# A change to a kernel

A Trainium2 kernel in Tile for eight cores. Each change is traced through the code before it is run; then its result is given, and at the end why.

## The inputs

From the reference program:

~~~python
kernel_name = 'mk_hybrid_d1_jaxref_r8_ff60ff'
~~~

The reference program's inputs, by name, type and shape, before any split over the cores:

~~~text
L0_attn_a_x: bfloat16 [8, 256, 256]
L0_attn_a_q_a_w: bfloat16 [192, 256]
L0_attn_a_q_b_w: bfloat16 [2048, 192]
L0_attn_a_kv_a_w: bfloat16 [128, 256]
L0_attn_a_kv_b_w: bfloat16 [3072, 64]
L0_attn_a_o_w: bfloat16 [256, 2048]
L0_attn_b_wq: bfloat16 [256, 16, 128]
L0_attn_b_wk: bfloat16 [256, 16, 128]
L0_attn_b_wv: bfloat16 [256, 16, 128]
L0_attn_b_wo: bfloat16 [16, 128, 256]
L0_ffn_Wg: bfloat16 [8, 256, 256]
L0_ffn_Wu: bfloat16 [8, 256, 256]
L0_ffn_Wd: bfloat16 [8, 256, 256]
L0_ffn_Wr: bfloat16 [256, 8]
L0_ffn_temperature: bfloat16 [1]
~~~

## The kernel

This version passes the check below. Lines that stand in the diff are not repeated here, as marked.

~~~python
import numpy as np
import ml_dtypes
from concourse import mybir
import concourse.bass as bass
F = mybir.dt.float32
B = mybir.dt.bfloat16
A = mybir.ActivationFunctionType
O = mybir.AluOpType
X = mybir.AxisListType.X
BF = ml_dtypes.bfloat16
CENTER = 1.0 / np.e
LOWER = 0.5 - np.log(4.0 / 3.0)
def input_shard_spec():
    return {"L0_attn_a_x": (("core_a", "core_b", "hbm"), None, None)}
def _consts():
    ident = np.eye(128, dtype=np.float32)
    perm = np.zeros((128, 384), np.float32)
    for j in range(64):
        perm[j, j] = perm[j, 64 + j] = 1.0
        perm[64 + j, 128 + j] = perm[64 + j, 192 + j] = 1.0
    for i in range(32):
        for base in (256, 320):
            perm[64 + 2 * i + 1, base + 2 * i] = -1.0
            perm[64 + 2 * i, base + 2 * i + 1] = 1.0
    t = np.arange(256, dtype=np.float32)[None, :]
    tha = (1.0 / 10000.0 ** (np.arange(0, 64, 2, dtype=np.float32) / 64)).astype(np.float32)
    anga = tha[(np.arange(128) % 64) // 2][:, None] * t
    thb = np.power(np.float32(10000.0), -np.arange(64, dtype=np.float32) / 64)
    angb = thb[np.arange(128) % 64][:, None] * t
    c0 = np.concatenate([ident, perm], 1).astype(BF)
    c1 = np.concatenate([np.cos(anga), np.sin(anga), np.cos(angb), np.sin(angb), -np.sin(angb)], 1).astype(BF)
    return c0, c1
def kernel(tc, ins, outs):
    nc = tc.nc
    V, S, G, T = nc.vector, nc.scalar, nc.gpsimd, nc.tensor
    out = outs[0]
    c0, c1 = _consts()
# ... lines 38 to 44 stand in the diff
        nc.sync.dma_start(out=x0[:], in_=ins["L0_attn_a_x"][0].rearrange("(t p) e -> p t e", p=128))
        C0 = wp.tile([128, 512], B, name="C0")
        nc.scalar.dma_start(out=C0[:], in_=c0d[:, :])
        kva = wp.tile([128, 256], B, name="kva")
        nc.sync.dma_start(out=kva[:], in_=ins["L0_attn_a_kv_a_w"][:, :])
        qa = wp.tile([96, 2, 256], B, name="qa")
        nc.sync.dma_start(out=qa[:], in_=ins["L0_attn_a_q_a_w"].rearrange("(t p) e -> p t e", p=96))
        qb = wp.tile([128, 16, 192], B, name="qb")
        kvb = ins["L0_attn_a_kv_b_w"].rearrange("(h j) c -> j h c", j=192)
        kvbk = wp.tile([64, 16, 64], B, name="kvbk")
        nc.scalar.dma_start(out=kvbk[:], in_=kvb[0:64])
        qbv = ins["L0_attn_a_q_b_w"].rearrange("(h p) r -> p h r", p=128)
        for g in range(2):
            nc.sync.dma_start(out=qb[:, g * 8:(g + 1) * 8, :], in_=qbv[:, g * 8:(g + 1) * 8, :])
        C1 = wp.tile([128, 5, 256], B, name="C1")
        nc.scalar.dma_start(out=C1[:], in_=c1d[:, :].rearrange("p (a t) -> p a t", a=5))
        kvbv = wp.tile([128, 16, 64], B, name="kvbv")
        nc.sync.dma_start(out=kvbv[:], in_=kvb[64:192])
        ow = wp.tile([128, 2, 2048], B, name="ow")
        nc.sync.dma_start(out=ow[:], in_=ins["L0_attn_a_o_w"].rearrange("(c p) f -> p c f", p=128))
        wr = wp.tile([128, 2, 8], B, name="wr")
        nc.sync.dma_start(out=wr[:], in_=ins["L0_ffn_Wr"].rearrange("(c p) e -> p c e", p=128))
        tmp_t = wp.tile([128, 1], B, name="tmp_t")
        nc.sync.dma_start(out=tmp_t[:], in_=ins["L0_ffn_temperature"][None, :].to_broadcast([128, 1]))
        wg = wp.tile([128, 2, 8, 256], B, name="wg")
        wu = wp.tile([128, 2, 8, 256], B, name="wu")
        wd = wp.tile([128, 2, 8, 256], B, name="wd")
        for e0 in (0, 4):
            for wt, nm in ((wg, "L0_ffn_Wg"), (wu, "L0_ffn_Wu"), (wd, "L0_ffn_Wd")):
                for c in range(2):
                    nc.sync.dma_start(out=wt[:, c, e0:e0 + 4, :],
                                      in_=ins[nm][e0:e0 + 4].rearrange("e (c p) f -> c p e f", p=128)[c])
        wq = wp.tile([128, 2, 16, 128], B, name="wq")
        wk_ = wp.tile([128, 2, 16, 128], B, name="wk")
        wv = wp.tile([128, 2, 2048], B, name="wv")
        wo = wp.tile([128, 16, 256], B, name="wo")
        nc.sync.dma_start(out=wq[:], in_=ins["L0_attn_b_wq"].rearrange("(c p) h d -> p c h d", p=128))
        nc.sync.dma_start(out=wk_[:], in_=ins["L0_attn_b_wk"].rearrange("(c p) h d -> p c h d", p=128))
        nc.sync.dma_start(out=wv[:], in_=ins["L0_attn_b_wv"].rearrange("(c p) h d -> p c (h d)", p=128))
        nc.sync.dma_start(out=wo[:], in_=ins["L0_attn_b_wo"].rearrange("h p m -> p h m"))
        ident = C0[:, 0:128]
# ... lines 86 to 99 stand in the diff
                eng = "sv"[ncopy[0] % 2]
                ncopy[0] += 1
            if eng == "s":
# ... lines 103 to 125 stand in the diff
            for t in range(2):
                T.transpose(pt[:, c, t * 96:(t + 1) * 96], qa[:, t, c * 128:(c + 1) * 128], ident[0:96, 0:96])
        copy(qaT[:, :, 0:192], pt[:, :, 0:192])
        copy(qaT[:, :, 192:256], pt[:, :, 128:192])
        kw = wp.tile([128, 2, 384], B, name="kw")
        for c in range(2):
            pk = ps([128, 384])
            T.matmul(pk[:], lhsT=kva[:, c * 128:(c + 1) * 128], rhs=perm, start=True, stop=True)
            copy(kw[:, c, :], pk[:])
        w2c = wp.tile([128, 16, 64], B, name="w2c")
        w2r = wp.tile([128, 16, 64], B, name="w2r")
        w2b = wp.tile([128, 16, 64], B, name="w2b")
        for g in range(2):
            pa, pb, pc, pd = ps([128, 8, 64]), ps([128, 8, 64]), ps([128, 8, 64]), ps([128, 8, 64])
            for j in range(8):
                h = g * 8 + j
                T.matmul(pa[:, j, :], lhsT=qb[0:64, h, 0:128], rhs=kvbk[:, h, :], start=True, stop=True)
                T.matmul(pb[:, j, :], lhsT=qb[64:128, h, 0:128], rhs=ident[64:128, 64:128], start=True, stop=True)
            for j in range(8):
                h = g * 8 + j
                T.matmul(pc[0:64, j, :], lhsT=qb[0:64, h, 128:192], rhs=kvbk[:, h, :], start=True, stop=True)
                T.matmul(pd[64:128, j, :], lhsT=qb[64:128, h, 128:192], rhs=ident[64:128, 64:128], start=True, stop=True)
            sl = slice(g * 8, g * 8 + 8)
            copy(w2c[:, sl, :], pa[:])
            copy(w2r[:, sl, :], pb[:])
            copy(w2b[0:64, sl, :], pc[0:64])
# ... lines 152 to 390 stand in the diff
~~~

## The check

Each version is built for the chip and then run in the instruction-level simulator with its race detector on. The run must end, and the outputs must be finite and agree with the reference within bounds. A version can fail by a data race, a semaphore race, a deadlock, NaN or inf, wrong values, a read of memory that it has not written, or a refusal by the build. The simulator fills memory that was never written with NaN and refuses most reads of bytes that still belong to an earlier tile. Tile gives a tile its slot at its first write; tiles of one tag take their slots in the order in which the code first writes them, while other ready work may be reordered; a deadlock over slots is found when the kernel is built.

## Change 1, to the kernel above

~~~diff
--- before.py
+++ after.py
@@ -38,7 +38,7 @@
     c0d = nc.inline_tensor(c0, name="const_perm")
     c1d = nc.inline_tensor(c1, name="const_rope")
     with tc.sbuf_pool(name="wts", bufs=1) as wp, tc.sbuf_pool(name="acts", bufs=1) as ap_, \
-            tc.sbuf_pool(name="work", bufs=6) as wk, tc.sbuf_pool(name="work2", bufs=2) as w2p, tc.psum_pool(name="ps", bufs=8) as pp:
+            tc.sbuf_pool(name="work", bufs=4) as wk, tc.sbuf_pool(name="work2", bufs=2) as w2p, tc.sbuf_pool(name="small", bufs=4) as sm, tc.psum_pool(name="ps", bufs=8) as pp:
         def ps(shape, dt=F):
             return pp.tile(shape, dt, tag="ps", name="ps")
         x0 = ap_.tile([128, 2, 256], B, name="x0")
@@ -86,14 +86,24 @@
         perm = C0[:, 128:512]
         cosa, sina, cosb = C1[:, 0, :], C1[:, 1, :], C1[:, 2, :]
         sinpm = C1[:, 3:5, :]
+        wr32 = wp.tile([128, 2, 8], F, name="wr32")
+        V.tensor_copy(wr32[:], wr[:])
+        id32 = wp.tile([128, 128], F, name="id32")
+        V.tensor_copy(id32[:], ident)
+        m8c = []
+        for i_ in range(2):
+            m8c.append(wp.tile([128, 8], F, name=f"m8c{i_}"))
+            V.memset(m8c[i_][:], -2.0)
+        cbias = wp.tile([128, 1], F, name="cbias")
+        V.memset(cbias[:], 0.5 - CENTER)
         mhalf = wp.tile([128, 2], F, name="mhalf")
         V.memset(mhalf[:], -0.5)
-        ebase = wp.tile([128, 2, 8], F, name="ebase")
-        V.memset(ebase[:], float(np.e))
         rtmp = wp.tile([128, 1], F, name="rtmp")
         V.reciprocal(rtmp[:], tmp_t[:])
         hrtmp = wp.tile([128, 1], F, name="hrtmp")
         V.tensor_scalar(hrtmp[:], rtmp[:], 0.5, None, op0=O.mult)
+        msched = tc.manual_schedule(engines={mybir.EngineType.PE})
+        msched.__enter__()
         ncopy = [0]
         def copy(o, i, eng=None):
             if eng is None:
@@ -103,23 +113,26 @@
                 S.copy(o, i)
             else:
                 V.tensor_copy(o, i)
-        def ln_T(x):
-            xn = w2p.tile([128, 2, 256], B, name="xn", tag="xn")
-            st = wk.tile([128, 2, 6], F, name="st", tag="st")
-            mv = wk.tile([128, 2, 2], F, name="mv", tag="mv")
-            rs = wk.tile([128, 2], F, name="rs", tag="rs")
-            xnT = w2p.tile([128, 2, 256], B, name="xnT", tag="xnT")
-            pt = ps([128, 2, 256], B)
-            for t in range(2):
-                V.bn_stats(st[:, t, :], x[:, t, :])
-                V.bn_aggr(mv[:, t, :], st[:, t, :])
-                G.tensor_scalar(rs[:, t:t + 1], mv[:, t, 1:2], 1e-5, None, op0=O.add)
-                G.tensor_tensor(rs[:, t:t + 1], rs[:, t:t + 1], mhalf[:, 0:1], op=O.pow)
-                V.tensor_scalar(xn[:, t, :], x[:, t, :], mv[:, t, 0:1], rs[:, t:t + 1], op0=O.subtract, op1=O.mult)
-                for c in range(2):
-                    T.transpose(pt[:, c, t * 128:(t + 1) * 128], xn[:, t, c * 128:(c + 1) * 128], ident)
-            V.tensor_copy(xnT[:], pt[:])
-            return xnT
+        def bc(ap, n):
+            return ap.unsqueeze(1).to_broadcast([128, n, ap.shape[-1]])
+        def ln(xt, dt, tag):
+            st = sm.tile([128, 6], F, name="st", tag="st")
+            mv = sm.tile([128, 2], F, name="mv", tag="mv")
+            rs = sm.tile([128, 1], F, name="rs", tag="rs")
+            xn = w2p.tile([128, 256], dt, name="xn", tag=tag)
+            V.bn_stats(st[:], xt)
+            V.bn_aggr(mv[:], st[:])
+            V.tensor_scalar(rs[:], mv[:, 1:2], 1e-5, None, op0=O.add)
+            G.tensor_tensor(rs[:], rs[:], mhalf[:, 0:1], op=O.pow)
+            V.tensor_scalar(xn[:], xt, mv[:, 0:1], rs[:], op0=O.subtract, op1=O.mult)
+            return xn
+        def lnT(xn, xnT, x32=None):
+            pt = ps([128, 2, 128], xn.dtype)
+            for c in range(2):
+                T.transpose(pt[:, c, :], xn[:, c * 128:(c + 1) * 128], ident if x32 is None else id32[:])
+            S.copy(xnT, pt[:])
+            if x32 is not None:
+                V.tensor_copy(x32, pt[:])
         qaT = wp.tile([128, 2, 256], B, name="qaT")
         pt = ps([128, 2, 256], B)
         for c in range(2):
@@ -152,239 +165,308 @@
             copy(w2b[64:128, sl, :], pd[64:128])
         owT = wp.tile([128, 16, 256], B, name="owT")
         wvo = wp.tile([128, 8, 256], B, name="wvo")
-        def prep_wvo():
-            for g in range(4):
-                po = ps([128, 4, 256], B)
-                for j in range(4):
-                    h = g * 4 + j
-                    for c in range(2):
-                        T.transpose(po[:, j, c * 128:(c + 1) * 128], ow[:, c, h * 128:(h + 1) * 128], ident)
-                copy(owT[:, g * 4:(g + 1) * 4, :], po[:])
-            for g in range(4):
-                pw = ps([128, 2, 256])
-                for j in range(2):
-                    h = 4 * g + 2 * j
-                    T.matmul(pw[0:64, j, :], lhsT=kvbv[:, h, :], rhs=owT[:, h, :], start=True, stop=True)
-                    T.matmul(pw[64:128, j, :], lhsT=kvbv[:, h + 1, :], rhs=owT[:, h + 1, :], start=True, stop=True)
-                copy(wvo[:, 2 * g:2 * g + 2, :], pw[:])
-        def attn_a(x, xo):
-            xnT = ln_T(x)
-            kc = ap_.tile([128, 256], B, name="kc")
-            k1 = ap_.tile([128, 256], B, name="k1")
-            k2 = ap_.tile([128, 256], B, name="k2")
-            cv = ap_.tile([128, 2, 65], B, name="cv")
-            pkk = ps([128, 2, 256])
-            pkc = ps([128, 512])
-            for m in range(2):
+        def prep_owT(g):
+            po = ps([128, 4, 256], B)
+            for j in range(4):
+                h = g * 4 + j
                 for c in range(2):
-                    T.matmul(pkk[:, m, :], lhsT=kw[:, c, (m + 1) * 128:(m + 2) * 128], rhs=xnT[:, c, :], start=c == 0, stop=c == 1)
-            for c in range(2):
-                T.matmul(pkc[:, 0:256], lhsT=kw[:, c, 0:128], rhs=xnT[:, c, :], start=c == 0, stop=c == 1)
-            for t in range(2):
-                for c in range(2):
-                    T.matmul(pkc[:, 256 + t * 64:256 + (t + 1) * 64], lhsT=xnT[:, c, t * 128:(t + 1) * 128], rhs=kw[:, c, 0:64], start=c == 0, stop=c == 1)
-            xq = ap_.tile([128, 2, 256], B, name="xq")
-            pq = ps([128, 2, 256])
-            for m in range(2):
-                for c in range(2):
-                    T.matmul(pq[:, m, :], lhsT=qaT[:, c, m * 128:(m + 1) * 128], rhs=xnT[:, c, :], start=c == 0, stop=c == 1)
-            S.copy(xq[:], pq[:])
-            S.copy(kc[:], pkc[:, 0:256])
-            S.copy(cv[:, :, 0:64], pkc[:, 256:384].rearrange("p (t c) -> p t c", t=2))
-            G.memset(cv[:, :, 64:65], 1.0)
-            kt_ = w2p.tile([128, 4, 256], B, name="kt", tag="kt")
-            V.tensor_tensor(kt_[:, 0:2, :], pkk[:], cosa.unsqueeze(1).to_broadcast([128, 2, 256]), op=O.mult)
-            V.tensor_tensor(kt_[:, 2:4, :], pkk[:], sina.unsqueeze(1).to_broadcast([128, 2, 256]), op=O.mult)
-            V.tensor_tensor(k1[:], kt_[:, 0, :], kt_[:, 3, :], op=O.add)
-            V.tensor_tensor(k2[:], kt_[:, 2, :], kt_[:, 1, :], op=O.subtract)
-            on = ap_.tile([128, 2, 16, 64], B, name="on_a", tag="on")
-            oT = ap_.tile([128, 8, 256], B, name="oT_a", tag="oT")
-            den = ap_.tile([128, 2, 16], F, name="den_a")
-            for i in range(4):
-                pc, pr = ps([128, 2, 256]), ps([128, 2, 256])
-                for j in range(2):
-                    p = 2 * i + j
-                    T.matmul(pc[:, j, :], lhsT=w2c[:, 2 * p:2 * p + 2, :], rhs=xq[:, 0, :], start=True, stop=False)
-                    T.matmul(pr[:, j, :], lhsT=w2r[:, 2 * p:2 * p + 2, :], rhs=xq[:, 0, :], start=True, stop=False)
-                    T.matmul(pc[:, j, :], lhsT=w2b[0:64, 2 * p:2 * p + 2, :], rhs=xq[0:64, 1, :], start=False, stop=True)
-                    T.matmul(pr[:, j, :], lhsT=w2b[64:128, 2 * p:2 * p + 2, :], rhs=xq[64:128, 1, :], start=False, stop=True)
-                qc = wk.tile([128, 2, 256], B, name="qc", tag="t1")
-                q1 = wk.tile([128, 2, 256], B, name="q1", tag="t2")
-                q2 = wk.tile([128, 2, 256], B, name="q2", tag="t3")
-                S.copy(qc[:], pc[:])
-                V.tensor_tensor(q1[:], pr[:], cosa.unsqueeze(1).to_broadcast([128, 2, 256]), op=O.mult)
-                V.tensor_tensor(q2[:], pr[:], sina.unsqueeze(1).to_broadcast([128, 2, 256]), op=O.mult)
-                for j in range(2):
-                    p = 2 * i + j
-                    sc = [ps([128, 2, 256]), ps([128, 2, 256])]
-                    pt = [wk.tile([128, 2, 256], B, name="pta", tag="t4") for _ in range(2)]
-                    for k in range(2):
-                        for n, (kk, qq) in enumerate(((kc, qc), (k1, q1), (k2, q2))):
-                            for h in range(2):
-                                r = slice(64 * h, 64 * h + 64)
-                                T.matmul(sc[h][:, k, :], lhsT=kk[r, k * 128:(k + 1) * 128], rhs=qq[r, j, :], start=n == 0, stop=n == 2)
-                    po = ps([128, 2, 2, 65])
+                    T.transpose(po[:, j, c * 128:(c + 1) * 128], ow[:, c, h * 128:(h + 1) * 128], ident)
+            V.tensor_copy(owT[:, g * 4:(g + 1) * 4, :], po[:])
+        def prep_wvo(g):
+            pw = ps([128, 2, 256])
+            for j in range(2):
+                h = 4 * g + 2 * j
+                T.matmul(pw[0:64, j, :], lhsT=kvbv[:, h, :], rhs=owT[:, h, :], start=True, stop=True)
+                T.matmul(pw[64:128, j, :], lhsT=kvbv[:, h + 1, :], rhs=owT[:, h + 1, :], start=True, stop=True)
+            V.tensor_copy(wvo[:, 2 * g:2 * g + 2, :], pw[:])
+        def route(x32, t):
+            z = ps([128, 8])
+            for c in range(2):
+                T.matmul(z[:], lhsT=x32[:, c, :], rhs=wr32[:, c, :], start=c == 0, stop=c == 1)
+            def tl(nm, n=8):
+                return sm.tile([128, n], F, name=nm, tag="r_" + nm)
+            th, nd, m1, w0, mx, mr, fb, se, w = [tl(n) for n in ("th", "nd", "m1", "w0", "mx", "mr", "fb", "se", "w")]
+            tt = tl("tt", 16)
+            ws, ne, S1 = [tl(n, 1) for n in ("ws", "ne", "S1")]
+            S.activation(th[:], z[:], A.Tanh, scale=hrtmp[:])
+            S.activation(nd[:], th[:], A.Abs, scale=0.5, bias=cbias[:])
+            S.activation(tt[:, 0:8], nd[:], A.Tanh, scale=5.0)
+            S.activation(tt[:, 8:16], nd[:], A.Tanh, scale=0.5 / 0.3)
+            V.tensor_scalar(m1[:], th[:], 2.0 * LOWER - 1.0, None, op0=O.is_ge)
+            V.scalar_tensor_tensor(m1[:], th[:], 0.0, m1[:], op0=O.is_le, op1=O.mult)
+            V.tensor_scalar(tt[:], tt[:], 1.0, 0.5, op0=O.add, op1=O.mult)
+            V.reciprocal(tt[:], tt[:])
+            V.scalar_tensor_tensor(w0[:], tt[:, 0:8], 1.0, m1[:], op0=O.subtract, op1=O.mult, accum_out=ws[:])
+            V.max(mx[:], tt[:, 8:16])
+            V.tensor_copy(m8c[t][:, 0:2], mx[:, 0:2])
+            V.match_replace(out=mr[:], in_to_replace=m8c[t][:], in_values=tt[:, 8:16], imm_value=1.0)
+            V.tensor_tensor(fb[:], tt[:, 8:16], mr[:], op=O.subtract)
+            V.tensor_scalar(ne[:], ws[:], 1e-8, None, op0=O.is_lt)
+            V.scalar_tensor_tensor(se[:], fb[:], ne[:], w0[:], op0=O.mult, op1=O.add, accum_out=S1[:])
+            V.tensor_scalar(S1[:], S1[:], 1e-8, None, op0=O.max)
+            V.reciprocal(S1[:], S1[:])
+            V.tensor_scalar(w[:], se[:], S1[:], None, op0=O.mult)
+            return w
+        def ffn_pre(xt, t):
+            xn = ln(xt, F, "xn32")
+            xnT = w2p.tile([128, 2, 128], B, name="xnT", tag="xnTf")
+            x32 = w2p.tile([128, 2, 128], F, name="x32", tag="x32")
+            def pe():
+                lnT(xn, xnT[:], x32[:])
+                return xnT, route(x32, t)
+            return pe
+        def ffn(pre, xs, xo, mid):
+            N, LAG = 16, 3
+            st = {}
+            hs = {}
+            acc = [None, None]
+            for n in range(N + LAG):
+                mid(n)
+                if n < N:
+                    t, e = divmod(n, 8)
+                    if e == 0:
+                        st[t] = pre[t]()
+                    xnT, w = st[t]
+                    pg = ps([128, 2, 2, 128])
+                    for i, wt in enumerate((wg, wu)):
+                        for f in range(2):
+                            for c in range(2):
+                                T.matmul(pg[:, i, f, :], lhsT=wt[:, c, e, f * 128:(f + 1) * 128], rhs=xnT[:, c, :], start=c == 0, stop=c == 1)
+                    sg = wk.tile([128, 2, 128], B, name="sg", tag="t1")
+                    hT = wk.tile([128, 2, 128], B, name="hT", tag="t2")
+                    S.activation(sg[:], pg[:, 0], A.Silu)
+                    V.tensor_tensor(hT[:], pg[:, 1], sg[:], op=O.mult)
+                    hs[n] = hT
+                if n >= LAG:
+                    m = n - LAG
+                    t, e = divmod(m, 8)
+                    hT, w = hs.pop(m), st[t][1]
+                    po = ps([128, 256])
+                    for f in range(2):
+                        T.matmul(po[:], lhsT=hT[:, f, :], rhs=wd[:, f, e, :], start=f == 0, stop=f == 1)
+                    src = xs[t] if e == 0 else acc[t][:]
+                    acc[t] = xo[t] if e == 7 else w2p.tile([128, 256], F, name="acc", tag=f"acc{t}")
+                    if e % 2 == 1:
+                        V.scalar_tensor_tensor(acc[t][:], po[:], w[:, e:e + 1], src, op0=O.mult, op1=O.add)
+                    else:
+                        es = w2p.tile([128, 256], F, name="es", tag="es")
+                        S.activation(es[:], po[:], A.Copy, scale=w[:, e:e + 1])
+                        G.tensor_tensor(acc[t][:], es[:], src, op=O.add)
+        x0f = x0
+        xnTa = ap_.tile([128, 2, 256], B, name="xnTa")
+        for t in range(2):
+            xn = ln(x0[:, t, :], B, "xnb")
+            lnT(xn, xnTa[:, :, t * 128:(t + 1) * 128])
+        kc = ap_.tile([128, 256], B, name="kc")
+        k1 = ap_.tile([128, 256], B, name="k1")
+        k2 = ap_.tile([128, 256], B, name="k2")
+        cv = ap_.tile([128, 2, 65], B, name="cv")
+        G.memset(cv[:, :, 64:65], 1.0)
+        pq = ps([128, 2, 256])
+        for m in range(2):
+            for c in range(2):
+                T.matmul(pq[:, m, :], lhsT=qaT[:, c, m * 128:(m + 1) * 128], rhs=xnTa[:, c, :], start=c == 0, stop=c == 1)
+        pkk = ps([128, 2, 256])
+        pkc = ps([128, 512])
+        for m in range(2):
+            for c in range(2):
+                T.matmul(pkk[:, m, :], lhsT=kw[:, c, (m + 1) * 128:(m + 2) * 128], rhs=xnTa[:, c, :], start=c == 0, stop=c == 1)
+        for c in range(2):
+            T.matmul(pkc[:, 0:256], lhsT=kw[:, c, 0:128], rhs=xnTa[:, c, :], start=c == 0, stop=c == 1)
+        for t in range(2):
+            for c in range(2):
+                T.matmul(pkc[:, 256 + t * 64:256 + (t + 1) * 64], lhsT=xnTa[:, c, t * 128:(t + 1) * 128], rhs=kw[:, c, 0:64], start=c == 0, stop=c == 1)
+        xq = ap_.tile([128, 2, 256], B, name="xq")
+        S.copy(xq[:], pq[:])
+        kt_ = ap_.tile([128, 4, 256], B, name="kt", tag="kt")
+        V.tensor_tensor(kt_[:, 0:2, :], pkk[:], bc(cosa, 2), op=O.mult)
+        V.tensor_tensor(kt_[:, 2:4, :], pkk[:], bc(sina, 2), op=O.mult)
+        S.copy(kc[:], pkc[:, 0:256])
+        S.copy(cv[:, :, 0:64], pkc[:, 256:384].rearrange("p (t c) -> p t c", t=2))
+        V.tensor_tensor(k1[:], kt_[:, 0, :], kt_[:, 3, :], op=O.add)
+        V.tensor_tensor(k2[:], kt_[:, 2, :], kt_[:, 1, :], op=O.subtract)
+        pta = [ap_.tile([128, 2, 256], B, name=f"pta{h}", tag=f"pt{h}") for h in range(16)]
+        on = [ap_.tile([128, 16, 64], B, name=f"ona{t}", tag=f"on{t}") for t in range(2)]
+        oTa = [ap_.tile([128, 8, 128], B, name=f"oTa{t}", tag=f"oT{t}") for t in range(2)]
+        denA = ap_.tile([128, 2, 16], F, name="denA")
+        qs = {}
+        def a_q(p):
+            pc, pr = ps([128, 256]), ps([128, 256])
+            T.matmul(pc[:], lhsT=w2c[:, 2 * p:2 * p + 2, :], rhs=xq[:, 0, :], start=True, stop=False)
+            T.matmul(pr[:], lhsT=w2r[:, 2 * p:2 * p + 2, :], rhs=xq[:, 0, :], start=True, stop=False)
+            T.matmul(pc[:], lhsT=w2b[0:64, 2 * p:2 * p + 2, :], rhs=xq[0:64, 1, :], start=False, stop=True)
+            T.matmul(pr[:], lhsT=w2b[64:128, 2 * p:2 * p + 2, :], rhs=xq[64:128, 1, :], start=False, stop=True)
+            qc = wk.tile([128, 256], B, name="qc", tag="t1")
+            q1 = wk.tile([128, 256], B, name="q1", tag="t2")
+            q2 = wk.tile([128, 256], B, name="q2", tag="t3")
+            S.copy(qc[:], pc[:])
+            V.tensor_tensor(q1[:], pr[:], cosa, op=O.mult)
+            V.tensor_tensor(q2[:], pr[:], sina, op=O.mult)
+            qs[p] = (qc, q1, q2)
+        def a_s(p):
+            sc = [ps([128, 2, 256]), ps([128, 2, 256])]
+            for k in range(2):
+                for n, (kk, qq) in enumerate(zip((kc, k1, k2), qs[p])):
                     for h in range(2):
-                        S.activation(pt[h][:], sc[h][:], A.Exp)
-                        for t in range(2):
-                            for k in range(2):
-                                T.matmul(po[:, t, h, :], lhsT=pt[h][:, k, t * 128:(t + 1) * 128], rhs=cv[:, k, :], start=k == 0, stop=k == 1)
-                    rc = wk.tile([128, 2, 2], F, name="rc", tag="rc")
-                    V.tensor_copy(den[:, :, 2 * p:2 * p + 2], po[:, :, :, 64])
-                    V.reciprocal(rc[:], po[:, :, :, 64])
-                    for t in range(2):
-                        V.tensor_tensor(on[:, t, 2 * p:2 * p + 2, :], po[:, t, :, 0:64], rc[:, t, :].unsqueeze(2).to_broadcast([128, 2, 64]), op=O.mult)
-            for g in range(2):
-                pt = ps([128, 4, 256], B)
-                for j in range(4):
-                    p = 4 * g + j
-                    for t in range(2):
-                        T.transpose(pt[:, j, t * 128:(t + 1) * 128], on[:, t, 2 * p:2 * p + 2, :], ident)
-                copy(oT[:, 4 * g:4 * g + 4, :], pt[:], "s")
-            for t in range(2):
-                po = ps([128, 256])
-                for p in range(8):
-                    T.matmul(po[:], lhsT=oT[:, p, t * 128:(t + 1) * 128], rhs=wvo[:, p, :], start=p == 0, stop=p == 7)
-                V.tensor_tensor(xo[:, t, :], po[:], x[:, t, :], op=O.add)
-        def route(xnT):
-            z = ps([128, 2, 8])
-            for t in range(2):
-                for c in range(2):
-                    T.matmul(z[:, t, :], lhsT=xnT[:, c, t * 128:(t + 1) * 128], rhs=wr[:, c, :], start=c == 0, stop=c == 1)
-            def tl(nm, shape=(128, 2, 8)):
-                return wk.tile(list(shape), F, name=nm, tag="r_" + nm)
-            inh, nd, e1, w, fb, m8, mr, t1 = [tl(n) for n in ("inh", "nd", "e1", "w", "fb", "m8", "mr", "t1")]
-            ws, ne, rr = [tl(n, (128, 2, 1)) for n in ("ws", "ne", "rr")]
-            S.activation(inh[:], z[:], A.Tanh, scale=hrtmp[:])
-            V.tensor_scalar(inh[:], inh[:], 0.5, 0.5, op0=O.mult, op1=O.add)
-            V.tensor_scalar(nd[:], inh[:], CENTER, None, op0=O.subtract)
-            V.scalar_tensor_tensor(nd[:], nd[:], -1.0, nd[:], op0=O.mult, op1=O.max)
-            G.tensor_scalar(e1[:], nd[:], -10.0, None, op0=O.mult)
-            G.tensor_tensor(e1[:], ebase[:], e1[:], op=O.pow)
-            G.tensor_scalar(fb[:], nd[:], -1.0 / 0.3, None, op0=O.mult)
-            G.tensor_tensor(fb[:], ebase[:], fb[:], op=O.pow)
-            V.tensor_scalar(w[:], inh[:], LOWER, None, op0=O.is_ge)
-            V.scalar_tensor_tensor(w[:], inh[:], 0.5, w[:], op0=O.is_le, op1=O.mult)
-            V.tensor_tensor(w[:], w[:], e1[:], op=O.mult)
-            V.reduce_sum(ws[:], w[:], axis=X)
-            V.tensor_scalar(ne[:], ws[:], 1e-8, None, op0=O.is_lt)
-            for t in range(2):
-                V.max(m8[:, t, :], fb[:, t, :])
-            V.memset(m8[:, :, 2:8], -2.0)
-            for t in range(2):
-                V.match_replace(out=mr[:, t, :], in_to_replace=m8[:, t, :], in_values=fb[:, t, :], imm_value=0.0)
-            V.tensor_tensor(fb[:], fb[:], mr[:], op=O.subtract)
-            V.reduce_sum(rr[:], fb[:], axis=X)
-            V.tensor_scalar(rr[:], rr[:], 1e-8, None, op0=O.max)
-            V.reciprocal(rr[:], rr[:])
-            V.tensor_tensor(rr[:], rr[:], ne[:], op=O.mult)
-            V.tensor_tensor(fb[:], fb[:], rr[:].to_broadcast([128, 2, 8]), op=O.mult)
-            V.tensor_tensor(w[:], w[:], fb[:], op=O.add)
-            V.reduce_sum(ws[:], w[:], axis=X)
-            V.tensor_scalar(ws[:], ws[:], 1e-8, None, op0=O.max)
-            V.reciprocal(ws[:], ws[:])
-            V.tensor_tensor(w[:], w[:], ws[:].to_broadcast([128, 2, 8]), op=O.mult)
-            return w
-        def ffn(x, xo):
-            xnT = ln_T(x)
-            w = route(xnT)
-            acc = x
-            for e in range(8):
-                pg, pu = ps([128, 2, 256]), ps([128, 2, 256])
-                for wt, p_ in ((wg, pg), (wu, pu)):
-                    for f in range(2):
-                        for c in range(2):
-                            T.matmul(p_[:, f, :], lhsT=wt[:, c, e, f * 128:(f + 1) * 128], rhs=xnT[:, c, :], start=c == 0, stop=c == 1)
-                sg = wk.tile([128, 2, 256], B, name="sg", tag="t1")
-                hT = wk.tile([128, 2, 256], B, name="hT", tag="t2")
-                S.activation(sg[:], pg[:], A.Silu)
-                V.tensor_tensor(hT[:], pu[:], sg[:], op=O.mult)
-                po = ps([128, 2, 256])
-                na = xo if e == 7 else w2p.tile([128, 2, 256], F, name="acc", tag="acc")
-                for t in range(2):
-                    for f in range(2):
-                        T.matmul(po[:, t, :], lhsT=hT[:, f, t * 128:(t + 1) * 128], rhs=wd[:, f, e, :], start=f == 0, stop=f == 1)
-                for t in range(2):
-                    V.scalar_tensor_tensor(na[:, t, :], po[:, t, :], w[:, t, e:e + 1], acc[:, t, :], op0=O.mult, op1=O.add)
-                acc = na
-        def attn_b(x, xo):
-            xnT = ln_T(x)
-            vs = ap_.tile([128, 2, 16, 129], B, name="vs")
-            G.memset(vs[:, :, :, 128:129], 1.0)
-            on = ap_.tile([128, 2, 16, 128], B, name="on_b", tag="on")
-            oT = ap_.tile([128, 16, 256], B, name="oT_b", tag="oT")
-            den = ap_.tile([128, 2, 16], F, name="den_b")
-            def rope(wt, p):
-                pe = ps([128, 2, 256])
+                        r = slice(64 * h, 64 * h + 64)
+                        T.matmul(sc[h][:, k, :], lhsT=kk[r, k * 128:(k + 1) * 128], rhs=qq[r, :], start=n == 0, stop=n == 2)
+            for h in range(2):
+                S.activation(pta[2 * p + h][:], sc[h][:], A.Exp)
+        def a_av(t, h0, nh):
+            po = ps([128, nh, 65])
+            for j in range(nh):
+                for k in range(2):
+                    T.matmul(po[:, j, :], lhsT=pta[h0 + j][:, k, t * 128:(t + 1) * 128], rhs=cv[:, k, :], start=k == 0, stop=k == 1)
+            rc = sm.tile([128, 4], F, name="rc", tag="rc")
+            V.tensor_copy(denA[:, t, h0:h0 + nh], po[:, :, 64])
+            V.reciprocal(rc[:, 0:nh], po[:, :, 64])
+            V.tensor_tensor(on[t][:, h0:h0 + nh, :], po[:, :, 0:64], rc[:, 0:nh].unsqueeze(2).to_broadcast([128, nh, 64]), op=O.mult)
+        def a_T(t):
+            pt = ps([128, 8, 128], B)
+            for p in range(8):
+                T.transpose(pt[:, p, :], on[t][:, 2 * p:2 * p + 2, :], ident)
+            S.copy(oTa[t][:], pt[:])
+        def a_o(t, xin, xo):
+            po = ps([128, 256])
+            for p in range(8):
+                T.matmul(po[:], lhsT=oTa[t][:, p, :], rhs=wvo[:, p, :], start=p == 0, stop=p == 7)
+            V.tensor_tensor(xo[:], po[:], xin, op=O.add)
+        def xt(nm, dt=F):
+            return [ap_.tile([128, 256], dt, name=f"{nm}_{t}") for t in range(2)]
+        x1, x2, x3, mine = xt("x1"), xt("x2"), xt("x3"), xt("mine", B)
+        a_q(0)
+        for p in range(8):
+            if p < 7:
+                a_q(p + 1)
+            a_s(p)
+            if 1 <= p <= 4:
+                prep_owT(p - 1)
+            if 4 <= p <= 7:
+                prep_wvo(p - 4)
+            if p % 2 == 1 and p >= 3:
+                a_av(0, 2 * (p - 3), 4)
+        a_av(0, 12, 4)
+        a_av(1, 0, 4)
+        a_T(0)
+        a_o(0, x0[:, 0, :], x1[0])
+        pre = [ffn_pre(x1[0][:], 0)]
+        for g in range(1, 4):
+            a_av(1, 4 * g, 4)
+        a_T(1)
+        a_o(1, x0[:, 1, :], x1[1])
+        pre.append(ffn_pre(x1[1][:], 1))
+        xnb = {}
+        def mid1(n):
+            if n == 13:
+                xnb[0] = ln(x2[0][:], B, "xnb")
+        ffn(pre, [x1[0][:], x1[1][:]], x2, mid1)
+        vs = [ap_.tile([128, 16, 129], B, name=f"vs{t}") for t in range(2)]
+        for t in range(2):
+            G.memset(vs[t][:, :, 128:129], 1.0)
+        onb = [ap_.tile([128, 16, 128], B, name=f"onb{t}", tag=f"on{t}") for t in range(2)]
+        oTb = [ap_.tile([128, 16, 128], B, name=f"oTb{t}", tag=f"oT{t}") for t in range(2)]
+        denB = ap_.tile([128, 2, 16], F, name="denB")
+        qk = [ap_.tile([128, 2, 2, 256], B, name=f"qk{p}") for p in range(8)]
+        ptb = [ap_.tile([128, 384], B, name=f"ptb{h}", tag=f"pt{h}") for h in range(16)]
+        xnTb = [ap_.tile([128, 2, 128], B, name=f"xnTb{t}") for t in range(2)]
+        def b_qk(p, t, pool_add):
+            ts = slice(t * 128, (t + 1) * 128)
+            pe = ps([128, 2, 2, 128])
+            for i, wt in enumerate((wq, wk_)):
                 for eo in range(2):
                     for c in range(2):
                         for h in range(2):
-                            T.matmul(pe[64 * h:64 * h + 64, eo, :], lhsT=wt[:, c, 2 * p + h, eo * 64:(eo + 1) * 64], rhs=xnT[:, c, :], start=c == 0, stop=c == 1)
-                qe = wk.tile([128, 2, 256], B, name="qe", tag="t1")
-                ca = wk.tile([128, 2, 256], B, name="ca", tag="t2")
-                sb_ = wk.tile([128, 2, 256], B, name="sb_", tag="t3")
-                qo = wk.tile([128, 2, 256], B, name="qo", tag="t4")
-                S.copy(qe[:], pe[:])
-                V.tensor_tensor(ca[:], qe[:], cosb.unsqueeze(1).to_broadcast([128, 2, 256]), op=O.mult)
-                V.tensor_tensor(sb_[:], qe[:], sinpm, op=O.mult)
-                V.tensor_tensor(qo[:, 0, :], ca[:, 0, :], sb_[:, 1, :], op=O.add)
-                V.tensor_tensor(qo[:, 1, :], ca[:, 1, :], sb_[:, 0, :], op=O.add)
-                return qo
-            for p in range(8):
-                q = rope(wq, p)
-                k = rope(wk_, p)
-                t, g = p // 4, p % 4
-                pv = ps([128, 512])
-                for c in range(2):
-                    T.matmul(pv[:], lhsT=xnT[:, c, t * 128:(t + 1) * 128], rhs=wv[:, c, g * 512:(g + 1) * 512], start=c == 0, stop=c == 1)
-                S.copy(vs[:, t, 4 * g:4 * g + 4, 0:128], pv[:].rearrange("p (h d) -> p h d", h=4))
-                sc = [ps([128, 384]), ps([128, 384])]
-                for kt, (oc, qs) in enumerate(((slice(0, 256), slice(0, 256)), (slice(256, 384), slice(128, 256)))):
-                    for eo in range(2):
-                        for h in range(2):
-                            r = slice(64 * h, 64 * h + 64)
-                            T.matmul(sc[h][:, oc], lhsT=k[r, eo, kt * 128:(kt + 1) * 128], rhs=q[r, eo, qs], start=eo == 0, stop=eo == 1)
-                for h in range(2):
-                    hh = 2 * p + h
-                    pt = ap_.tile([128, 384], B, name=f"ptb{hh}")
-                    S.activation(pt[:], sc[h][:], A.Exp, scale=1.0 / 128.0)
-                    dg = pt[:].rearrange("p (a b) -> p a b", b=128)[:, 0:3:2, :]
-                    G.affine_select(dg, dg, pattern=[[0, 2], [1, 128]], compare_op=O.is_ge, fill=0.0, base=0, channel_multiplier=-1)
-                    pts.append(pt)
-            for hh in range(16):
-                pt = pts[hh]
-                po = ps([128, 2, 129])
-                T.matmul(po[:, 0, :], lhsT=pt[:, 0:128], rhs=vs[:, 0, hh, :], start=True, stop=True)
-                T.matmul(po[:, 1, :], lhsT=pt[:, 128:256], rhs=vs[:, 0, hh, :], start=True, stop=False)
-                T.matmul(po[:, 1, :], lhsT=pt[:, 256:384], rhs=vs[:, 1, hh, :], start=False, stop=True)
-                V.tensor_copy(den[:, :, hh], po[:, :, 128])
-                rc = wk.tile([128, 2], F, name="rcb", tag="rcb")
-                V.reciprocal(rc[:], po[:, :, 128])
-                V.tensor_tensor(on[:, :, hh, :], po[:, :, 0:128], rc[:].unsqueeze(2).to_broadcast([128, 2, 128]), op=O.mult)
-                if hh % 4 == 3:
-                    pT = ps([128, 4, 256], B)
-                    for j in range(4):
-                        for t in range(2):
-                            T.transpose(pT[:, j, t * 128:(t + 1) * 128], on[:, t, hh - 3 + j, :], ident)
-                    copy(oT[:, hh - 3:hh + 1, :], pT[:], "s")
+                            T.matmul(pe[64 * h:64 * h + 64, i, eo, :], lhsT=wt[:, c, 2 * p + h, eo * 64:(eo + 1) * 64], rhs=xnTb[t][:, c, :], start=c == 0, stop=c == 1)
+            qe = wk.tile([128, 4, 128], B, name="qe", tag="t1")
+            ca = wk.tile([128, 2, 2, 128], B, name="ca", tag="t2")
+            sb_ = wk.tile([128, 2, 2, 128], B, name="sb_", tag="t3")
+            S.copy(qe[:], pe[:].rearrange("p a b t -> p (a b) t"))
+            V.tensor_tensor(ca[:].rearrange("p a b t -> p (a b) t"), qe[:], bc(cosb[:, ts], 4), op=O.mult)
+            V.tensor_tensor(sb_[:], qe[:].rearrange("p (a b) t -> p a b t", a=2), sinpm[:, :, ts].unsqueeze(1).to_broadcast([128, 2, 2, 128]), op=O.mult)
+            en = G if pool_add else V
+            for eo in range(2):
+                en.tensor_tensor(qk[p][:, :, eo, ts], ca[:, :, eo, :], sb_[:, :, 1 - eo, :], op=O.add)
+        def b_v(t, g, eng):
+            pv = ps([128, 512])
+            for c in range(2):
+                T.matmul(pv[:], lhsT=xnTb[t][:, c, :], rhs=wv[:, c, g * 512:(g + 1) * 512], start=c == 0, stop=c == 1)
+            copy(vs[t][:, 4 * g:4 * g + 4, 0:128], pv[:].rearrange("p (h d) -> p h d", h=4), eng)
+        def b_s(p):
+            sc = [ps([128, 384]), ps([128, 384])]
+            for kt, (oc, qs_) in enumerate(((slice(0, 256), slice(0, 256)), (slice(256, 384), slice(128, 256)))):
+                for eo in range(2):
+                    for h in range(2):
+                        r = slice(64 * h, 64 * h + 64)
+                        T.matmul(sc[h][:, oc], lhsT=qk[p][r, 1, eo, kt * 128:(kt + 1) * 128], rhs=qk[p][r, 0, eo, qs_], start=eo == 0, stop=eo == 1)
+            for h in range(2):
+                pt = ptb[2 * p + h]
+                S.activation(pt[:], sc[h][:], A.Exp, scale=1.0 / 128.0)
+                dg = pt[:].rearrange("p (a b) -> p a b", b=128)[:, 0:3:2, :]
+                G.affine_select(dg, dg, pattern=[[0, 2], [1, 128]], compare_op=O.is_ge, fill=0.0, base=0, channel_multiplier=-1)
+        def b_av(t, h0, nh):
+            po = ps([128, nh, 129])
+            for j in range(nh):
+                pt = ptb[h0 + j]
+                if t == 0:
+                    T.matmul(po[:, j, :], lhsT=pt[:, 0:128], rhs=vs[0][:, h0 + j, :], start=True, stop=True)
+                else:
+                    T.matmul(po[:, j, :], lhsT=pt[:, 128:256], rhs=vs[0][:, h0 + j, :], start=True, stop=False)
+                    T.matmul(po[:, j, :], lhsT=pt[:, 256:384], rhs=vs[1][:, h0 + j, :], start=False, stop=True)
+            rc = sm.tile([128, 4], F, name="rc", tag="rc")
+            V.tensor_copy(denB[:, t, h0:h0 + nh], po[:, :, 128])
+            V.reciprocal(rc[:, 0:nh], po[:, :, 128])
+            V.tensor_tensor(onb[t][:, h0:h0 + nh, :], po[:, :, 0:128], rc[:, 0:nh].unsqueeze(2).to_broadcast([128, nh, 128]), op=O.mult)
+        def b_T(t, g):
+            pT = ps([128, 8, 128], B)
+            for j in range(8):
+                T.transpose(pT[:, j, :], onb[t][:, 8 * g + j, :], ident)
+            S.copy(oTb[t][:, 8 * g:8 * g + 8, :], pT[:])
+        def b_o(t):
+            po = ps([128, 256])
+            for h in range(16):
+                T.matmul(po[:], lhsT=oTb[t][:, h, :], rhs=wo[:, h, :], start=h == 0, stop=h == 15)
+            V.tensor_tensor(x3[t][:], po[:], x2[t][:], op=O.add)
+        lnT(xnb[0], xnTb[0][:])
+        xnb[1] = ln(x2[1][:], B, "xnb")
+        for p in range(8):
+            b_qk(p, 0, p % 2 == 1)
+            if p % 2 == 1:
+                b_v(0, p // 2, "s")
+        lnT(xnb[1], xnTb[1][:])
+        avd = 0
+        for p in range(8 + 3):
+            if p < 8:
+                b_qk(p, 1, p % 2 == 1)
+            if 2 <= p < 10:
+                b_s(p - 2)
+            if p < 8 and p % 2 == 1:
+                b_v(1, p // 2, "v")
+            while avd + 3 <= 2 * (p - 3) and avd < 15:
+                b_av(0, avd, 3)
+                avd += 3
+        b_av(0, 12, 3)
+        b_av(0, 15, 1)
+        b_av(1, 0, 3)
+        b_T(0, 0)
+        b_T(0, 1)
+        b_av(1, 3, 3)
+        b_av(1, 6, 3)
+        b_o(0)
+        pre = [ffn_pre(x3[0][:], 0)]
+        b_av(1, 9, 3)
+        b_av(1, 12, 3)
+        b_av(1, 15, 1)
+        b_T(1, 0)
+        b_T(1, 1)
+        b_o(1)
+        pre.append(ffn_pre(x3[1][:], 1))
+        ffn(pre, [x3[0][:], x3[1][:]], mine, lambda n: None)
+        msched.__exit__(None, None, None)
+        every = ap_.tile([128, 2, 8, 256], B, name="every")
+        with tc.collective(replica_groups=[list(range(8))], shared_outs=[every[:]], sems=2) as cc:
             for t in range(2):
-                po = ps([128, 256])
-                for h in range(16):
-                    T.matmul(po[:], lhsT=oT[:, h, t * 128:(t + 1) * 128], rhs=wo[:, h, :], start=h == 0, stop=h == 15)
-                V.tensor_tensor(xo[:, t, :], po[:], x[:, t, :], op=O.add)
-        pts = []
-        prep_wvo()
-        x1 = ap_.tile([128, 2, 256], F, name="x1")
-        x2 = ap_.tile([128, 2, 256], F, name="x2")
-        x3 = ap_.tile([128, 2, 256], F, name="x3")
-        mine = ap_.tile([128, 2, 256], B, name="mine")
-        attn_a(x0, x1)
-        ffn(x1, x2)
-        attn_b(x2, x3)
-        ffn(x3, mine)
-        every = ap_.tile([128, 8, 512], B, name="every")
-        with tc.collective(replica_groups=[list(range(8))], shared_outs=[every[:]], sems=1) as cc:
-            (recv,) = cc.sems
-            cc.remote_dma_broadcast_einops(every[:], mine[:].rearrange("p t e -> p (t e)"), remote_sem=recv, repeat="R p f -> S p R f")
-            cc.wait_inc(recv, 16, acquire=[every[:]])
-        nc.sync.dma_start(out=out.rearrange("r (t p) e -> p r t e", p=128), in_=every[:].rearrange("p r (t e) -> p r t e", t=2))
+                cc.remote_dma_broadcast_einops(every[:, t], mine[t][:], remote_sem=cc.sems[t], repeat="R p f -> S p R f")
+            for t in range(2):
+                cc.wait_inc(cc.sems[t], 16, acquire=[every[:, t]])
+        for t in range(2):
+            nc.sync.dma_start(out=out.rearrange("r (t p) e -> t p r e", p=128)[t], in_=every[:, t])
~~~

### Trace

1. The hunks, in order.
- Pools: `work` goes from 6 to 4 bufs, and a pool `small` (4 bufs) is new. PSUM stays at 8 one-bank slots of tag `ps`.
- Constants: `wr32`, `id32`, `m8c0/1` and `cbias` are added, `ebase` is removed, and a `manual_schedule` on PE is entered.
- `ln_T` splits into `ln` and `lnT`.
- Attention A, `route`, `ffn` and attention B are rewritten per token half, with tags `pt{h}`, `on{t}`, `oT{t}`, `t1` to `t3`, `acc{t}`, `es`, `xnb`, `xn32`, `xnTf`, `x32`.
- The collective becomes two broadcasts on two semaphores, and the output two DMAs.

2. Is there SBUF space? Bytes per partition, rounded to 32.
- `wts`: loads up to `wr` and `tmp_t` 23616; `wg/wu/wd` 24576; `wq/wk/wv/wo` 32768; `wr32`, `id32`, `m8c`, `cbias`, `mhalf`, `rtmp`, `hrtmp` 768; `qaT` 1024; `kw` 1536; `w2*` 6144; `owT` 8192; `wvo` 4096. Sum 102720.
- `acts`: `x0`, `xnTa`, `kc/k1/k2`, `cv`, `xq`, `kt` 6944; `pt{h}` 16×1024 = 16384; `on` 8192; `oT` 8192; `denA/B` 256; `x1..x3` 6144; `mine` 1024; `vs` 8256; `qk` 16384; `xnTb` 1024; `every` 8192. Sum 80992.
- `work`: 3 tags × 1024 × 4 = 12288. `work2`: 6144 × 2 = 12288.
- `small`: 576 × 4 = 2304.
- Total 210592. The Trainium skill gives about 208 KiB usable, 212992 bytes, so about 2400 are left. The fit is narrow but holds.

3. Can four `t2` slots deadlock in `ffn`? `LAG` is 3. At n=3 the live tiles are `hT` 0, 1, 2 and the new 3, exactly four. The same trip then runs m=0, whose matmuls read `hT` 0, so n=4 finds a slot. At n=15 tiles 12 to 15 are live and m=12 drains one; n=16 to 18 allocate none. `sg` dies in its own trip. `t1` to `t3` in attention A hold at most pairs p and p+1. Four slots suffice.

4. Does PE in program order meet a slot held by a later instruction? Each `ps` tile is evacuated right after its matmuls, or after those of the few tiles opened with it. The most open at once is four (`pa,pb,pc,pd`), against 8. `xn32` is written by `pre[0]` and `pre[1]`: two slots, consumed at n=0 and n=8. The second FFN comes after both reads. `r_w` needs two live of four. `xnb[0]` taken at n=13 is read by `lnT(xnb[0], ...)` before `xnb[1]` exists. No cycle appears.

5. Is `x2[0]` written before `mid1(13)` reads it? Half 0 ends at m=7, that is n=10: `acc[t] = xo[t] if e == 7`. It is written three trips earlier.

6. Are the attention A heads covered? `a_av(0, 2 * (p - 3), 4)` runs at p=3, 5, 7 with h0=0, 4, 8, then 12. At p=3, `pta` 0 to 3 came from p=0, 1. Half 1 takes 0, 4, 8, 12. `prep_owT` runs g=0..3 at p=1..4; `prep_wvo` runs g=0..3 at p=4..7. At p=4 group 0 of `owT` was already written at p=1. `a_o` comes after all of them.

7. Is attention B covered? `avd` moves to 3 at p=5, 6 at p=6, 9 at p=8 and 12 at p=9; at p=10, 15 <= 14 is false. Then `b_av(0, 12, 3)` and `b_av(0, 15, 1)` finish heads 12 to 15. Half 1 takes 0, 3, 6, 9, 12, 15. `b_s(p-2)` follows `b_qk(p-2, 1)`, so both halves of `qk` exist. `vs[0]` is filled in the first loop, `vs[1]` by p=7, and the ones column by `G.memset`. All bytes have writers.

8. PSUM sizes and groups. `pg` and `pe` are 2048 bytes, `po` in `b_av` 1548, `pT` 2048 in bf16: one bank each. Could a `start` destroy an open sum? In `b_qk`, h=0 and h=1 are open together on partitions 0-63 and 64-127. The skill's PSUM page clears bits only in the written quadrants, so they are independent. In `a_s` the two row halves target separate banks, and k=0 is complete before k=1 starts. In `b_av` each j closes before the next.

9. Do ScalarE and VectorE collide on a bank? `lnT` has `S.copy(xnT, pt[:])` then `V.tensor_copy(x32, pt[:])` on one bank, and `pg` is read by both. Tile serialises any two engines' accesses to one bank of a tensor, so the reads do not overlap.

10. Operands. Fp32 transposes pair `xn` F, `id32` F and `pt` F. GpSimd gets only SBUF, `es`, `src`, `acc`, `ca`, `sb_`, `qk` and `rs` among it. Each VectorE add takes at most one PSUM tensor. `A.Copy` with `scale=w[:, e:e+1]` is a [128,1] pointer; the skill allows scale as such a pointer, and names special operand handling for Copy without detail.

11. Is the routing algebra unchanged? `nd` = |0.5·th + 0.5 − CENTER|. (tanh(5nd)+1)/2 is sigmoid(10nd), whose reciprocal is 1+exp(−10nd); subtracting 1 gives the old `e1`. The 0.5/0.3 scale gives 1+exp(−nd/0.3). `match_replace` puts 1.0 at the top two, so `fb` is the exponential there and 0 elsewhere. −2.0 matches nothing. The mask `th >= 2*LOWER-1`, `th <= 0` equals the old one. `se = fb*ne + w0`: the old fallback was scaled to sum one first, but the last division by `S1` cancels that, and `w0` is 0 when `ne` is 1. Both `accum_out` uses need a sum; the skill does not say which operation folds for this instruction. Inside the mask `nd` is at most about 0.16, so cancellation is harmless.

12. Rope B: `sb_` 0 is qe0·sin, `sb_` 1 is −qe1·sin, and `sb_[:, :, 1 - eo, :]` crosses them as before. The `p (a b) t` views agree with `pe`'s i, eo order.

13. Collective: `every[:, t]` is [128, 8, 256] and `mine[t][:]` is [128, 256], fitting `R p f -> S p R f`. Could one broadcast's arrivals satisfy the other's wait? Each t has its own `cc.sems[t]`, waits for 16 and acquires its own slice. The output views `t p r e` match, and each DMA follows its acquire.

14. No step yields a fault. The riskiest access is `hT` at four slots, closed by `hs.pop(m)` and the matmuls on `hT` in the same trip; next comes the SBUF total, with some 2400 bytes left. What remains open is builder detail of `accum_out` and `A.Copy`. The forecast is a pass.

Verdict before the run: it passes the check (chance of passing: 77 in 100).

### Result

The version passed the check.

## Why change 1 passed

A near version produced NaN or inf:

~~~text
concourse.bass_interp.WorkerFailure: Worker process crashed during simulation: 1 (exit code 1), 2 (exit code 1), 3 (exit code 1), 4 (exit code 1), 5 (exit code 1), 6 (exit code 1), 7 (exit code 1), 8 (exit code 1)
Worker 1 raised bass_rust.NonfiniteError: ps_1861 has 49152 nan elements, 37.5%
(The other workers' errors are in this exception's `raised`, and on stderr.)
~~~

From that version to this one:

~~~diff
--- before.py
+++ after.py
@@ -445,4 +445,5 @@
                 b_av(0, avd, 3)
                 avd += 3
+        b_av(0, 12, 3)
         b_av(0, 15, 1)
         b_av(1, 0, 3)
~~~

The loop in attention B leaves a remainder, and two calls after it close it. Under `while avd + 3 <= 2 * (p - 3) and avd < 15`, `avd` reaches 3, 6, 9 and 12 at p = 5, 6, 8 and 9. At p = 10 the test is 15 <= 14, so heads 12 to 14 of half 0 are left to `b_av(0, 12, 3)`; `b_av(0, 15, 1)` then writes head 15.

The near version lacks that first call. `b_T(0, 1)` then transposes heads 8 to 15 of `onb[0]` into a `pT` of 128 × 8 × 128 = 131072 elements. Three of eight heads are 128 × 3 × 128 = 49152 elements, 37.5%, exactly the message's count, so `ps_1861` is likely this `pT`.

Those heads take bytes 3072 to 3839 per partition of the `on0` slot. The earlier `ona0` filled only 2048 bytes, so nothing wrote them before. The rule comes from the check: memory never written holds NaN.

The four `t2` slots equal the four `hT` tiles live at n=3 with `LAG` 3, and the matmuls of the same trip free one; no run shown here tells whether fewer slots would fail.

On a chip. No chip run of this version is shown, and a pass in the simulator leaves that open.

The trace in hindsight. The forecast was right. Step 7 decided it: it ran `avd` to 12, found "15 <= 14 is false", and named `b_av(0, 12, 3)` and `b_av(0, 15, 1)` as the calls that finish heads 12 to 15; the near version, which lacks the first, confirms the need for it. Recounted: 210592 bytes in step 2, four `hT` tiles in step 3, n=10 in step 5, 1548 bytes in step 8 and 16 increments in step 13 all hold. The pass settles, for the build and the simulator, the two doubts left open: the `accum_out` fold of step 11 and `A.Copy` with a pointer scale of step 10. The final ranking put `hT` and SBUF space ahead of the head cover, which is where the near version broke.

To carry over. When a loop issues work in groups behind a lagging bound, run its counter to the last trip and check that the calls after it write every remaining head before the transpose that reads them.
